# A change to a kernel

A Trainium2 kernel in Tile for eight cores. Each change is traced through the code before it is run; then its result is given, and at the end why.

## The inputs

From the reference program:

~~~python
kernel_name = 'mk_xattn_ffn_d2_seqx_r8_618804'
~~~

The reference program's inputs, by name, type and shape, before any split over the cores:

~~~text
x: bfloat16 [16, 128, 256]
ctx_2048: bfloat16 [16, 128, 256]
L0_xattn_Wh: bfloat16 [2, 128, 128]
L0_xattn_wg_w: bfloat16 [256, 256]
L0_xattn_wo_w: bfloat16 [256, 256]
L0_xattn_gn_gamma: bfloat16 [256]
L0_xattn_gn_beta: bfloat16 [256]
L0_ffn_w_gate: bfloat16 [256, 8]
L0_ffn_w1: bfloat16 [8, 256, 512]
L0_ffn_w3: bfloat16 [8, 256, 512]
L0_ffn_w2: bfloat16 [8, 512, 256]
L1_ffn_w_gate: bfloat16 [256, 64]
L1_ffn_w_shared_up: bfloat16 [256, 128]
L1_ffn_w_shared_down: bfloat16 [64, 256]
L1_ffn_w_up: bfloat16 [64, 256, 64]
L1_ffn_w_down: bfloat16 [64, 32, 256]
~~~

## The kernel

This version passes the check below.

~~~python
import math
from concourse import bass, mybir
from concourse.masks import make_identity
from concourse.kernels.custom_comms import mesh
F32 = mybir.dt.float32
BF = mybir.dt.bfloat16
I32 = mybir.dt.int32
ALU = mybir.AluOpType
ACT = mybir.ActivationFunctionType
AX = mybir.AxisListType
GROUPS = [list(range(8))]
EXP, SILU = frozenset({0}), frozenset({18})
TANH = frozenset({0, 18})
NBH = 6
TANH0, TANH1, SH0 = (2, 3), (), True
LAT = dict(TT=0.0, TV=0.2, TS=0.2, VV=0.13, VT=0.16, VS=0.13, VG=0.16, SS=0.14, SV=0.15, ST=0.17, SG=0.2, GG=0.11, GV=0.07, GS=0.1, DD=0.0)
OFFLOAD = [(b, x) for b in range(2) for x in range(1, 6)]
def input_shard_spec():
    return {}
class Bank:
    def __init__(self, kind):
        self.kind, self.ops, self.slot, self.tile, self.read = kind, [], None, None, {}
    def __getitem__(self, k):
        return (self, k)
    def f(self, lo, hi, rows=slice(None)):
        return self.tile[rows, lo:hi]
    def b(self, lo, hi):
        return self.tile[:, lo // 2:(hi + 1) // 2].bitcast(BF)
class Op:
    def __init__(self, seq, eng, cost, fn, pr, tset, delay):
        self.seq, self.eng, self.cost, self.fn, self.pr, self.tset, self.delay = seq, eng, cost, fn, pr, tset, delay
        self.deps, self.users, self.banks, self.start, self.end = {}, 0, [], None, None
class Plan:
    def __init__(self):
        self.ops, self.wr, self.rd, self.pr = [], {}, {}, 0.0
    def op(self, eng, cost, fn, r=(), w=(), tset=None, delay=0.0, pr=None, behind=()):
        o = Op(len(self.ops), eng if isinstance(eng, tuple) else (eng,), cost, fn, self.pr if pr is None else pr, tset, delay)
        for k in r:
            if k in self.wr:
                o.deps[self.wr[k]] = True
        for k in w:
            if k in self.wr:
                o.deps[self.wr[k]] = True
            for q in self.rd.get(k, ()):
                o.deps[q] = True
        for k in r:
            self.rd.setdefault(k, []).append(o)
        for k in w:
            self.wr[k], self.rd[k] = o, []
        for k in list(r) + list(w):
            b = k[0] if isinstance(k, tuple) and isinstance(k[0], Bank) else k
            if isinstance(b, Bank) and b not in o.banks:
                o.banks.append(b)
                b.ops.append(o)
        o.deps.pop(o, None)
        for d in behind:
            o.deps[d] = False
        o.name = [k for k in w if not isinstance(k, Bank)] or [k for k in r if not isinstance(k, Bank)]
        self.ops.append(o)
        return o
    def schedule(self):
        free = dict(T=0.8, V=0.8, S=1.6, G=1.2, D=0.0, B=0.0)
        table = 0
        slots = {"h": list(range(NBH)), "m": list(range(7, NBH - 2, -1))}
        owner = [None] * 8
        order, history = [], [[] for _ in range(8)]
        wait = {o: len(o.deps) for o in self.ops}
        users = {o: [] for o in self.ops}
        for o in self.ops:
            for d in o.deps:
                users[d].append(o)
        left = {}
        ready = [o for o in self.ops if not wait[o]]
        base = {o: {e: 0.0 for e in o.eng} for o in ready}
        def freed(s):
            u = owner[s]
            if u is None:
                return 0.0
            return None if left.get(u, len(u.ops)) else u.last + 0.12
        while ready:
            cands = []
            for o in ready:
                t0, pick = 0.0, []
                for b in o.banks:
                    if b.slot is None:
                        got = [(f, s) for s in slots[b.kind] if s not in [x for _, x in pick] for f in (freed(s),) if f is not None]
                        if not got:
                            t0 = None
                            break
                        f, s = min(got, key=lambda g: g[0])
                        t0 = max(t0, f)
                        pick.append((b, s))
                if t0 is None:
                    continue
                for e in o.eng:
                    t = max(t0, free[e], base[o][e])
                    if e in "VS":
                        other = "S" if e == "V" else "V"
                        for b in o.banks:
                            t = max(t, b.read.get(other, 0.0))
                    c = o.cost[e] if isinstance(o.cost, dict) else o.cost
                    sw = e == "S" and bool(o.tset) and table not in o.tset
                    if sw:
                        t = max(t, free[e] + 1.3)
                    cands.append((t + c, t, e, c, sw, o, pick))
            assert cands, "no operation can run"
            best = {}
            for c in cands:
                if c[5] not in best or c[:2] < best[c[5]][:2]:
                    best[c[5]] = c
            cands = list(best.values())
            first = min(cands, key=lambda c: (c[1], c[5].pr, c[5].seq))
            near = [c for c in cands if c[2] == first[2] and c[1] <= first[1] + (0.25 if first[2] != "D" else 0.0)]
            calm = [c for c in near if not c[4]]
            endt, t, e, c, sw, o, pick = min(calm or near, key=lambda c: (c[5].pr, c[5].seq))
            for b, s in pick:
                b.slot, owner[s] = s, b
                left[b], b.last, b.read = len(b.ops), 0.0, {}
                history[s].append(b)
            if sw:
                table = min(o.tset)
            o.start, o.where = t, e
            free[e] = t + c
            o.end = free[e] + o.delay
            for b in o.banks:
                b.read[e] = o.end + 0.13
                left[b] -= 1
                b.last = max(b.last, o.end)
            ready.remove(o)
            order.append(o)
            for u in users[o]:
                wait[u] -= 1
                if not wait[u]:
                    ready.append(u)
                    base[u] = {}
                    for x in u.eng:
                        m = 0.0
                        for d, real in u.deps.items():
                            lat = LAT.get(d.where + x, 0.2)
                            m = max(m, d.end + lat if real else d.start + 0.1)
                        base[u][x] = m
        assert len(order) == len(self.ops), "some operations never ran"
        self.history = history
        return sorted(order, key=lambda o: (o.start, o.seq))
    def idle(self, order, until, least):
        spans = [[(min(o.start for o in b.ops), max(o.end for o in b.ops)) for b in h] for h in self.history]
        t, gaps = 0.8, []
        for o in [o for o in order if o.where == "T"]:
            if o.start - t > least and o.start < until:
                for s in range(8):
                    if all(e + 0.3 < t or a > o.start - 0.01 for a, e in spans[s]):
                        gaps.append((t, o.start, s))
                        break
            t = o.start + o.cost
        return gaps
def kernel(tc, ins, outs):
    nc = tc.nc
    with (
        tc.sbuf_pool(name="cst", bufs=1) as cst,
        tc.sbuf_pool(name="wts", bufs=1) as wts,
        tc.sbuf_pool(name="act", bufs=1) as act,
        tc.psum_pool(name="ps", bufs=1) as ps,
        tc.manual_schedule(),
    ):
        _body(tc, nc, ins, outs[0], cst, wts, act, ps)
def _body(tc, nc, ins, out, cst, wts, act, ps):
    V, S, G, T = nc.vector, nc.scalar, nc.gpsimd, nc.tensor
    E = dict(V=V, S=S, G=G)
    P = Plan()
    op = P.op
    banks = [ps.tile([128, 512], F32, name=f"bank{i}") for i in range(8)]
    def mm(o, a, b, st, sp):
        return T.matmul(o, lhsT=a, rhs=b, start=st, stop=sp)
    def after(inst, dep, why):
        tc.add_manual_dep(
            inst.ins, dep.ins.name,
            mybir.DependencyInfo(mybir.DependencyClass.Sync, mybir.DependencyReason.DATA), reason=why,
        )
    def copy(e, o, i):
        if e == "S":
            S.copy(o, i)
        else:
            E[e].tensor_copy(o, i)
    def scaled(e, o, i, sc):
        if e == "S":
            S.activation(o, i, ACT.Identity, scale=sc)
        else:
            V.tensor_scalar(o, i, sc, None, ALU.mult)
    CP256 = dict(S=0.28, V=0.22)
    CP512 = dict(S=0.48, V=0.34)
    count = [0]
    def sb(shape, dt, pool=act):
        count[0] += 1
        return pool.tile(shape, dt, name=f"t{count[0]}")
    x_sb = sb([128, 2, 256], BF)
    c_sb = sb([128, 2, 256], BF)
    wh = sb([128, 2, 128], BF, wts)
    wg = sb([128, 2, 256], BF, wts)
    wo = sb([128, 2, 256], BF, wts)
    gam = sb([128, 2], BF, cst)
    bet = sb([128, 2], BF, cst)
    wga0 = sb([128, 2, 8], BF, wts)
    w1 = [sb([128, 2, 512], BF, wts) for e in range(8)]
    w3 = [sb([128, 2, 512], BF, wts) for e in range(8)]
    w2 = [sb([128, 4, 256], BF, wts) for e in range(8)]
    wga1 = sb([128, 2, 64], BF, wts)
    wsu = sb([128, 2, 128], BF, wts)
    wsd = sb([64, 256], BF, wts)
    wup = [sb([128, 16, 2, 64], BF, wts) for q in range(4)]
    wdn = sb([128, 16, 256], BF, wts)
    wur = sb([128, 2, 2, 16, 64], I32, wts)
    queue = [()]
    def load(t, src, cost, w, r=(), hold=None, eng="sync", now=False, **kw):
        def go(e):
            i = getattr(nc, eng).dma_start(out=t, in_=src, **kw)
            if hold:
                after(i, hold[0], "hold the weights behind the exchange of the scores")
        if now:
            go(None)
            go = lambda e: None
        queue[0] = [op("D", cost, go, r, [w], delay=1.2, behind=queue[0])]
    chunk = lambda a: a.rearrange("(c p) f -> p c f", p=128)
    pair = lambda a: a.rearrange("(p c) f -> p c f", c=2)
    nc.scalar.dma_start(out=wh[:], in_=ins["L0_xattn_Wh"][:, :, :].rearrange("h d e -> d h e"))
    spid = nc.sync.partition_id()
    for t, n in ((x_sb, "x"), (c_sb, "ctx_2048")):
        nc.sync.dma_start(out=t[:], in_=ins[n][:, :, :].rearrange("(b r) s d -> r s b d", b=2)[bass.ds(spid, 1)].rearrange("r s b d -> (r s) b d"))
    nc.sync.dma_start(out=wg[:], in_=chunk(ins["L0_xattn_wg_w"][:, :]))
    nc.sync.dma_start(out=wo[:], in_=chunk(ins["L0_xattn_wo_w"][:, :]))
    op("D", 0.01, lambda e: None, [], ["wh"], delay=2.75)
    op("D", 0.01, lambda e: None, [], ["x"], delay=3.62)
    op("D", 0.01, lambda e: None, [], ["c"], delay=3.95)
    op("D", 0.01, lambda e: None, [], ["wg", "wo"], delay=5.0)
    op("D", 0.01, lambda e: None, [], ["gb", "wga0"], delay=7.8)
    hold = [None]
    def load_c(e, r=(), h=None, part=("w1", "w3", "w2"), now=False):
        for n, t in (("w1", w1), ("w3", w3), ("w2", w2)):
            if n in part:
                load(t[e][:], chunk(ins["L0_ffn_" + n][e, :, :]), 0.79, (n, e), r, h, now=now)
    load_c(0, now=True)
    nc.sync.dma_start(out=gam[:], in_=ins["L0_xattn_gn_gamma"][:].rearrange("(c p) -> p c", p=128), allow_slow_non_contiguous=True)
    nc.sync.dma_start(out=bet[:], in_=ins["L0_xattn_gn_beta"][:].rearrange("(c p) -> p c", p=128), allow_slow_non_contiguous=True)
    nc.sync.dma_start(out=wga0[:], in_=chunk(ins["L0_ffn_w_gate"][:, :]))
    load_c(1, part=("w1", "w3"), now=True)
    every = sb([128, 8, 256], BF)
    cnts = [sb([128, 64], BF) for b in range(2)]
    ally = [sb([128, 8, 256], BF) for b in range(2)]
    dsts = {"a": every, "c0": cnts[0], "c1": cnts[1], "y0": ally[0], "y1": ally[1]}
    group = tc.collective(replica_groups=GROUPS, shared_outs=[d[:] for d in dsts.values()], sems=5)
    cc = group.__enter__()
    last = [()]
    def send(stream, src, key, wkey, pattern, wire, lat):
        def go(e):
            dst, sem = dsts[stream][:], cc.sems[list(dsts).index(stream)]
            inc = cc.remote_dma_broadcast_einops(dst, src, remote_sem=sem, repeat=pattern)
            cc.wait_inc(sem, inc, acquire=[dst])
        last[0] = [op("G", 0.1, go, [key], [("sent", stream)], delay=0.08, behind=last[0])]
        op("D" if stream[0] == "y" else "B", wire, lambda e: None, [("sent", stream)], [wkey], delay=lat)
    idb = sb([128, 128], BF, cst)
    make_identity(nc, idb[:])
    iop = sb([128, 1], F32, cst)
    G.iota(iop[:], pattern=[[1, 1]], base=0, channel_multiplier=1, allow_small_or_imprecise_dtypes=True)
    iof = sb([128, 128], F32, cst)
    G.iota(iof[:], pattern=[[1, 128]], base=0, channel_multiplier=0, allow_small_or_imprecise_dtypes=True)
    junk = sb([128, 256], BF, cst)
    V.memset(junk[:], 0.5)
    mhalf = sb([128, 2], F32, cst)
    V.memset(mhalf[:], -0.5)
    vpid = nc.vector.partition_id()
    e1 = sb([128, 2, 128], F32, cst)
    gt = sb([128, 2], F32, cst)
    gs = [1.0 - 2.0 ** (-5.0 - h) for h in range(2)]
    def stats(src, rkeys, mv, key):
        st = sb([128, 6], F32)
        op("V", 0.34, lambda e: V.bn_stats(st[:], src()), rkeys, [("st", key)])
        op("V", 0.07, lambda e: V.bn_aggr(mv, st[:]), [("st", key)], [("mv", key)])
    def rsqrt(dst, var, eps, n, rkeys, key, scale=1.0):
        op("V", 0.07, lambda e: V.tensor_scalar(dst, var, scale, eps, ALU.mult, ALU.add), rkeys, [("ve", key)])
        op("G", 0.34 + 0.16 * n, lambda e: G.tensor_tensor(dst, dst, mhalf[:, 0:n], ALU.pow), [("ve", key)], [("rs", key)])
    rs = sb([128, 2], F32, cst)
    gr = sb([128, 2], F32, cst)
    dm = sb([128, 2, 128], F32, cst)
    def gts(e):
        for h in range(2):
            S.activation(gt[:, h:h + 1], iop[:], ACT.Exp, scale=math.log(gs[h]))
    def e1s(e):
        for h in range(2):
            S.activation(e1[:, h, :], iof[:], ACT.Exp, scale=-math.log(gs[h]))
    def rss(e):
        V.reciprocal(rs[:], gt[:])
        for h in range(2):
            k = 1.0 / gs[h] - 1.0
            V.tensor_scalar(rs[:, h:h + 1], rs[:, h:h + 1], 128.0 / gs[h] / k, -128.0 / k, ALU.mult, ALU.add)
    P.pr = 0.5
    op("S", 0.2 + 1.3, gts, [], ["gt"])
    op("S", 0.4, e1s, [], ["e1"])
    op("V", 0.35, rss, ["gt"], ["rs_"])
    op("G", 0.68, lambda e: G.tensor_tensor(rs[:], rs[:], mhalf[:], ALU.pow), ["rs_"], ["rs"])
    op("V", 0.07, lambda e: V.tensor_tensor(gr[:], gt[:], rs[:], ALU.mult), ["gt", "rs"], ["gr"])
    for h in range(2):
        op("V", 0.2, lambda e, h=h: V.tensor_scalar(dm[:, h, :], e1[:, h, :], gr[:, h:h + 1], None, ALU.mult), ["gr", "e1"], [("dm", h)])
        op("G", 0.24, lambda e, h=h: G.affine_select(dm[:, h, :], dm[:, h, :], pattern=[[1, 128]], compare_op=ALU.is_ge, fill=0.0, base=0, channel_multiplier=-1), [], [("dm", h)])
    P.pr = -1.0
    whT = sb([128, 2, 128], BF)
    W2 = sb([128, 2, 128], BF)
    xn = sb([128, 2, 256], BF)
    xT = sb([128, 2, 2, 128], BF)
    cT = sb([128, 2, 2, 128], BF)
    K2 = sb([128, 2, 256], BF)
    part = sb([128, 256], BF)
    mv0 = sb([128, 2, 2], F32)
    rs0 = sb([128, 2], F32)
    def trans(src, rkey, dst, dkey, n, cost):
        p = Bank("m")
        def go(e):
            for k in range(n):
                T.transpose(p.b(k * 128, (k + 1) * 128), src(k), idb[:])
        op("T", 0.07 * n, go, [rkey], [p])
        op(("S", "V"), cost, lambda e: copy(e, dst, p.b(0, n * 128)), [p], [dkey])
    trans(lambda k: wh[:, k, :], "wh", whT[:].rearrange("p h t -> p (h t)"), "whT", 2, CP256)
    p = Bank("m")
    op("T", 0.14, lambda e, p=p: [mm(p.f(h * 128, (h + 1) * 128), whT[:, h, :], whT[:, h, :], True, True) for h in range(2)], ["whT"], [p])
    op(("S", "V"), CP256, lambda e, p=p: copy(e, W2[:].rearrange("p h t -> p (h t)"), p.f(0, 256)), [p], ["W2"])
    P.pr = -2.0
    for b in range(2):
        stats(lambda b=b: x_sb[:, b, :], ["x"], mv0[:, b, :], ("0", b))
        rsqrt(rs0[:, b:b + 1], mv0[:, b, 1:2], 1e-5, 1, [("mv", ("0", b))], ("0", b))
        op("V", 0.26, lambda e, b=b: V.tensor_scalar(xn[:, b, :], x_sb[:, b, :], mv0[:, b, 0:1], rs0[:, b:b + 1], ALU.subtract, ALU.mult), [("rs", ("0", b)), "x"], [("xn", b)])
    P.pr = -1.0
    trans(lambda k: c_sb[:, k % 2, (k // 2) * 128:(k // 2 + 1) * 128], "c", cT[:].rearrange("p h b t -> p (h b t)"), "cT", 4, CP512)
    for h in range(2):
        p = Bank("h")
        op("T", 0.14, lambda e, p=p, h=h: mm(p.f(0, 256), W2[:, h, :], cT[:, h].rearrange("p b t -> p (b t)"), True, True), ["W2", "cT"], [p])
        op(("S", "V"), dict(S=0.26, V=0.34), lambda e, p=p, h=h: copy(e, K2[:, h, :], p.f(0, 256)), [p], [("K2", h)])
    P.pr = -1.5
    p = [Bank("h"), Bank("h")]
    for b in range(2):
        op("T", 0.14, lambda e, p=p, b=b: [T.transpose(p[h].b(b * 128, (b + 1) * 128), xn[:, b, h * 128:(h + 1) * 128], idb[:]) for h in range(2)], [("xn", b)], [p[0][b], p[1][b]])
    for h in range(2):
        op(("S", "V"), CP256, lambda e, p=p, h=h: copy(e, xT[:, h].rearrange("p b t -> p (b t)"), p[h].b(0, 256)), [p[h][0], p[h][1]], [("xT", h)])
    p = Bank("m")
    for h in range(2):
        op("T", 0.14, lambda e, p=p, h=h: [mm(p.f(h * 128, (h + 1) * 128), K2[:, h, b * 128:(b + 1) * 128], xT[:, h, b, :], b == 0, b == 1) for b in range(2)], [("K2", h), ("xT", h)], [p[h]])
    def parts(e, p=p):
        hold[0] = V.tensor_tensor(part[:], p.f(0, 256), dm[:].rearrange("p h t -> p (h t)"), ALU.mult)
    op("V", 0.34, parts, [p[0], p[1], ("dm", 0), ("dm", 1)], ["part"])
    send("a", part[:], "part", "every", "R p f -> S p R f", 1.46, 0.12)
    op("D", 2.0, lambda e: None, ["part"], ["behind"])
    P.pr = 1.0
    tri = sb([128, 128], BF, cst)
    ones = sb([128, 16], BF, cst)
    oall = sb([128, 128], BF, cst)
    rtab = sb([128, 8], F32, cst)
    rmask = sb([128, 128], BF, cst)
    e8 = sb([128, 8], F32, cst)
    def consts(e):
        G.memset(tri[:], 1.0)
        G.affine_select(tri[:], tri[:], pattern=[[1, 128]], compare_op=ALU.is_ge, fill=0.0, base=0, channel_multiplier=-1)
        G.memset(ones[:], 1.0)
        G.memset(e8[:], math.exp(30.0))
        G.memset(oall[:], 1.0 / 16.0)
        G.memset(rtab[:], 1.0 / 16.0)
        G.affine_select(rtab[:], rtab[:], pattern=[[16, 8]], compare_op=ALU.is_gt, fill=0.0, base=0, channel_multiplier=-1)
    def rmasks(e):
        V.tensor_copy(rmask[:], rtab[:, bass.ds(vpid, 1)].to_broadcast([128, 128]))
    op("G", 1.02, consts, ["every"][:0] + ["part"], ["consts"])
    op("V", 0.2, rmasks, ["consts"], ["rmask"])
    vs = sb([128, 2, 2], F32)
    vf = sb([128, 2, 2, 128], F32)
    Vc = sb([128, 2, 2, 2, 128], BF)
    gamf = sb([128, 2], F32, cst)
    betf = sb([128, 2], F32, cst)
    WgT = sb([128, 2, 256], F32)
    WbT = sb([128, 2, 256], BF)
    xB = sb([128, 2, 256], F32)
    op("V", 0.14, lambda e: (V.tensor_copy(gamf[:], gam[:]), V.tensor_copy(betf[:], bet[:])), ["gb"], ["gbf"], pr=1.0)
    for b in range(2):
        p = Bank("m")
        op("T", 0.14, lambda e, p=p, b=b: [mm(p.f(h * 128, (h + 1) * 128), cT[:, h, b, :], wh[:, h, :], True, True) for h in range(2)], ["cT", "wh"], [p], pr=1.1 + b)
        for h in range(2):
            op("S", 0.25, lambda e, p=p, b=b, h=h: S.activation(vf[:, b, h, :], p.f(h * 128, (h + 1) * 128), ACT.Identity, accum_out=vs[:, b, h:h + 1]), [p], [("vf", b, h)], pr=1.1 + b)
            op("V", 0.07, lambda e, b=b, h=h: V.tensor_scalar(vs[:, b, h:h + 1], vs[:, b, h:h + 1], -1.0 / 256.0, None, ALU.mult), [("vf", b, h)], [("vs", b, h)], pr=1.1 + b)
            op("V", 0.2, lambda e, b=b, h=h: V.tensor_scalar(Vc[:, b, h, h, :], vf[:, b, h, :], vs[:, b, h:h + 1], None, ALU.add), [("vf", b, h), ("vs", b, h)], [("Va", b, h)], pr=1.1 + b)
            op("V", 0.14, lambda e, b=b, h=h: V.tensor_copy(Vc[:, b, h, 1 - h, :], vs[:, b, h:h + 1].to_broadcast([128, 128])), [("vs", b, h)], [("Vb", b, h)], pr=1.1 + b)
    Vk = lambda b: [(n, b, h) for n in ("Va", "Vb") for h in range(2)]
    for f in range(2):
        p = Bank("h")
        op("T", 0.22, lambda e, p=p, f=f: [mm(p.f(0, 256), wg[:, c, f * 128:(f + 1) * 128], xT[:, c].rearrange("p b t -> p (b t)"), c == 0, c == 1) for c in range(2)], [("xT", 0), ("xT", 1), "wg"], [p], pr=1.0)
        op("V", 0.39, lambda e, p=p, f=f: V.tensor_scalar(WgT[:, f, :], p.f(0, 256), 0.0, gamf[:, f:f + 1], ALU.max, ALU.mult), [p, "gbf"], [("WgT", f)], pr=1.0)
        op("V", 0.39, lambda e, p=p, f=f: V.tensor_scalar(WbT[:, f, :], p.f(0, 256), 0.0, betf[:, f:f + 1], ALU.max, ALU.mult), [p, "gbf"], [("WbT", f)], pr=1.2)
    for b in range(2):
        p = Bank("h")
        op("T", 0.28, lambda e, p=p, b=b: [mm(p.f(0, 256), WbT[:, f, b * 128:(b + 1) * 128], wo[:, f, :], f == 0, f == 1) for f in range(2)], [("WbT", 0), ("WbT", 1), "wo"], [p], pr=1.3 + b)
        op("V", 0.34, lambda e, p=p, b=b: V.tensor_tensor(xB[:, b, :], p.f(0, 256), x_sb[:, b, :], ALU.add), [p, "x"], [("xB", b)], pr=1.3 + b)
    sil = sb([128, 1], F32, cst)
    op("S", 0.06, lambda e: S.activation(sil[:], iop[:], ACT.Silu), [("vf", 1, 1), "e1"], ["sil"], tset=SILU, pr=1.5)
    ab = sb([128, 256], BF)
    AT = sb([128, 2, 128], BF)
    for h in range(2):
        hs_ = slice(h * 128, (h + 1) * 128)
        p = Bank("m")
        op("T", 0.53, lambda e, p=p, k=hs_: [mm(p.f(0, 128), idb[:], every[:, r, k], r == 0, r == 7) for r in range(8)], ["every"], [p], pr=0)
        op("S", 0.16, lambda e, p=p, k=hs_: S.activation(ab[:, k], p.f(0, 128), ACT.Abs), [p], [("ab", h)], pr=0)
        op("V", 0.1, lambda e, h=h, k=hs_: V.tensor_scalar(AT[:, h, :], ab[:, k], 1.0, None, ALU.max), [("ab", h)], [("AT", h)], pr=0)
    x1 = sb([128, 2, 256], F32)
    mvg = sb([128, 2, 2], F32)
    rsg = sb([128, 2], F32)
    x1T = [sb([128, 2, 128], BF) for b in range(2)]
    x1L = [sb([128, 2, 128], BF) for b in range(2)]
    x3T = [sb([128, 2, 128], BF) for b in range(2)]
    x3L = [sb([128, 2, 128], BF) for b in range(2)]
    def ln_q(b, n):
        mv = sb([128, 2], F32)
        r = sb([128, 1], F32)
        k = (n, b)
        stats(lambda: x1[:, b, :], [("x1", b)], mv[:], k)
        rsqrt(r[:], mv[:, 1:2], 256e-5, 1, [("mv", k)], k, 256.0)
        return mv, r
    def ln_head(b, n):
        mv = sb([128, 2], F32)
        r = sb([128, 1], F32)
        xc = sb([128, 256], F32)
        k = (n, b)
        stats(lambda: x1[:, b, :], [("x1", b)], mv[:], k)
        rsqrt(r[:], mv[:, 1:2], 1e-5, 1, [("mv", k)], k)
        op("V", 0.26, lambda e: V.tensor_scalar(xc[:], x1[:, b, :], mv[:, 0:1], None, ALU.subtract), [("x1", b), ("mv", k)], [("xc", k)])
        return xc, r
    def ln_hilo(b, n, xc, r, dT, dL, strided, kT, kL, prl):
        hi = sb([128, 256], BF)
        lo = sb([128, 256], BF)
        k = (n, b)
        view = (lambda t: lambda c: t[:].rearrange("p (d c) -> p c d", c=2)[:, c, :]) if strided else (lambda t: lambda c: t[:, c * 128:(c + 1) * 128])
        op(("V", "S"), dict(V=0.26, S=0.4), lambda e: scaled(e, hi[:], xc[:], r[:]), [("xc", k), ("rs", k)], [("hi", k)])
        trans(view(hi), ("hi", k), dT[:].rearrange("p c t -> p (c t)"), kT, 2, CP256)
        keep, P.pr = P.pr, prl
        op("V", 0.4, lambda e: V.scalar_tensor_tensor(lo[:], xc[:], r[:], hi[:], ALU.mult, ALU.subtract), [("xc", k), ("rs", k), ("hi", k)], [("lo", k)])
        trans(view(lo), ("lo", k), dL[:].rearrange("p c t -> p (c t)"), kL, 2, CP256)
        P.pr = keep
    wt0 = sb([128, 2, 8], F32)
    for b in range(2):
        P.pr = 0 if b == 0 else 2.2
        zT = sb([128, 2, 128], BF)
        p = Bank("m")
        op("T", 0.28, lambda e, p=p, b=b: [mm(p.f(0, 256), AT[:, h, :], Vc[:, b, h].rearrange("p h e -> p (h e)"), h == 0, h == 1) for h in range(2)], [("AT", 0), ("AT", 1)] + Vk(b), [p])
        sq = sb([128, 256], BF)
        op("S", 0.36, lambda e, p=p, b=b, sq=sq: S.activation(sq[:], p.f(0, 256), ACT.Square, accum_out=mvg[:, b, 0:1]), [p], [("mv", ("g", b))])
        rsqrt(rsg[:, b:b + 1], mvg[:, b, 0:1], 1e-3, 1, [("mv", ("g", b))], ("g", b), 1.0 / 256.0)
        p = Bank("h")
        op("T", 0.28, lambda e, p=p, b=b: [mm(p.f(h2 * 128, (h2 + 1) * 128), Vc[:, b, h, h2, :], AT[:, h, :], h == 0, h == 1) for h2 in range(2) for h in range(2)], [("AT", 0), ("AT", 1)] + Vk(b), [p])
        op("V", 0.34, lambda e, p=p, b=b, zT=zT: V.tensor_tensor(zT[:], p.f(0, 256).rearrange("p (f s) -> p f s", f=2), WgT[:, :, b * 128:(b + 1) * 128], ALU.mult), [p, ("WgT", 0), ("WgT", 1)], [("zT", b)])
        p = Bank("m")
        op("T", 0.28, lambda e, p=p, b=b, zT=zT: [mm(p.f(0, 256), zT[:, f, :], wo[:, f, :], f == 0, f == 1) for f in range(2)], [("zT", b), "wo"], [p])
        op("V", 0.4, lambda e, p=p, b=b: V.scalar_tensor_tensor(x1[:, b, :], p.f(0, 256), rsg[:, b:b + 1], xB[:, b, :], ALU.mult, ALU.add), [p, ("rs", ("g", b)), ("xB", b)], [("x1", b)])
        xc, r = ln_head(b, "l1")
        ln_hilo(b, "l1", xc, r, x1T[b], x1L[b], False, ("x1T", b), ("x1L", b), 1.0 if b == 0 else 2.3)
        P.pr = 1.0 if b == 0 else 2.3
        tl, m8, ex, sm = sb([128, 8], F32), sb([128, 8], F32), sb([128, 8], F32), sb([128, 1], F32)
        p = Bank("m")
        op("T", 0.1, lambda e, p=p, b=b: [mm(p.f(0, 8), t[:, c, :], wga0[:, c, :], i + c == 0, i + c == 2) for i, t in enumerate((x1T[b], x1L[b])) for c in range(2)], [("x1T", b), ("x1L", b), "wga0"], [p])
        op("S", 0.06, lambda e, p=p, tl=tl: S.activation(tl[:], p.f(0, 8), ACT.Tanh, scale=1.0 / 30.0), [p], [("tl", b)], tset=TANH)
        op("V", 0.08, lambda e, tl=tl, m8=m8: V.max(m8[:], tl[:]), [("tl", b)], [("m8", b)])
        op("V", 0.13, lambda e, tl=tl, m8=m8, ex=ex: V.tensor_scalar(ex[:], tl[:], m8[:, 0:1], None, ALU.subtract), [("tl", b), ("m8", b)], [("ex", b)])
        op("G", 1.62, lambda e, ex=ex: G.tensor_tensor(ex[:], e8[:], ex[:], ALU.pow), ["consts"], [("ex", b)])
        op("V", 0.08, lambda e, ex=ex, sm=sm: V.tensor_reduce(sm[:], ex[:], AX.X, ALU.add), [("ex", b)], [("sm", b)])
        op("V", 0.07, lambda e, sm=sm: V.reciprocal(sm[:], sm[:]), [], [("sm", b)])
        op("V", 0.14, lambda e, tl=tl, m8=m8, ex=ex: V.scalar_tensor_tensor(ex[:], tl[:], m8[:, 1:2], ex[:], ALU.is_ge, ALU.mult), [("tl", b), ("m8", b)], [("ex", b)])
        op("V", 0.13, lambda e, b=b, ex=ex, sm=sm: V.tensor_scalar(wt0[:, b, :], ex[:], sm[:], None, ALU.mult), [("ex", b), ("sm", b)], [("wt0", b)])
    go_on = ["behind"]
    load_c(1, go_on, hold, ("w2",))
    for e in range(2, 8):
        load_c(e, go_on)
    load(wga1[:], pair(ins["L1_ffn_w_gate"][:, :]), 0.18, "wga1", go_on)
    load(wsu[:], pair(ins["L1_ffn_w_shared_up"][:, :]), 0.2, "wsu", go_on)
    load(wsd[:], ins["L1_ffn_w_shared_down"][:, :], 0.1, "wsd", go_on)
    for q in range(4):
        load(wup[q][:], ins["L1_ffn_w_up"][q * 16:(q + 1) * 16, :, :].rearrange("e (p c) f -> p e c f", c=2), 2.91, ("wup", q), go_on)
    for g in range(2):
        load(wdn[g::2, :, :], ins["L1_ffn_w_down"][:, :, :].rearrange("e (j g) d -> g e j d", g=2)[g], 1.6, ("wdn", g), go_on)
    yts = [sb([128, 256], F32) for _ in range(2)]
    slh = [(sb([128, 512], BF), sb([128, 4, 128], BF)) for _ in range(8)]
    for b in range(2):
        for e8_ in range(8):
            P.pr = 2.0 if b == 0 else 4.0
            p1, p3 = Bank("h"), Bank("h")
            sl, hT = slh[e8_]
            ks, kh = ("sl", e8_), ("hT", e8_)
            for w, p, n in ((w1, p1, "w1"), (w3, p3, "w3")):
                def go(e, w=w, p=p, b=b, x=e8_):
                    for i in range(4):
                        for c in range(2):
                            mm(p.f(i * 128, (i + 1) * 128), w[x][:, c, i * 128:(i + 1) * 128], x1T[b][:, c, :], c == 0, c == 1)
                op("T", 0.53, go, [(n, e8_), ("x1T", b)], [p])
            op("S", 0.48, lambda e, p1=p1, sl=sl: S.activation(sl[:], p1.f(0, 512), ACT.Silu), [p1], [ks], tset=SILU)
            op("V", 0.6, lambda e, p3=p3, sl=sl, hT=hT: V.tensor_tensor(hT[:].rearrange("p i t -> p (i t)"), p3.f(0, 512), sl[:], ALU.mult), [p3, ks], [kh])
            p = Bank("m")
            op("T", 0.53, lambda e, p=p, hT=hT, x=e8_: [mm(p.f(0, 256), hT[:, i, :], w2[x][:, i, :], i == 0, i == 3) for i in range(4)], [kh, ("w2", e8_)], [p], pr=P.pr + 0.1)
            if (b, e8_) in OFFLOAD:
                yt = yts[e8_ % 2]
                op("S", 0.36, lambda e, p=p, b=b, x=e8_, yt=yt: S.activation(yt[:], p.f(0, 256), ACT.Identity, scale=wt0[:, b, x:x + 1]), [p, ("wt0", b)], [("yt", e8_ % 2)], pr=P.pr + 0.05)
                op("G", 0.68, lambda e, b=b, yt=yt: G.tensor_tensor(x1[:, b, :], x1[:, b, :], yt[:], ALU.add), [("yt", e8_ % 2)], [("x1", b)])
            else:
                op("V", 0.4, lambda e, p=p, b=b, x=e8_: V.scalar_tensor_tensor(x1[:, b, :], p.f(0, 256), wt0[:, b, x:x + 1], x1[:, b, :], ALU.mult, ALU.add), [p, ("wt0", b)], [("x1", b)])
    mk = sb([128, 2, 64], BF)
    lgs = sb([128, 1, 64], F32)
    wr = sb([128, 2, 64], F32)
    cnt = [sb([16, 64], BF) for b in range(2)]
    hh = [sb([128, 16, 128], BF) for b in range(2)]
    t2 = [sb([128, 16, 128], BF) for b in range(2)]
    hs = [sb([64, 128], BF) for b in range(2)]
    wvT = [sb([128, 128], BF) for b in range(2)]
    yos = [sb([128, 256], BF) for b in range(2)]
    logit = [None]
    def stage_d(b):
        P.pr = 3.0 if b == 0 else 0.5
        mv, r = ln_q(b, "l2")
        q = sb([128, 256], BF)
        op("V", 0.32, lambda e: V.tensor_scalar(q[:], x1[:, b, :], mv[:, 0:1], r[:], ALU.subtract, ALU.mult), [("x1", b), ("mv", ("l2", b)), ("rs", ("l2", b))], [("q", b)])
        mx, sm = sb([128, 2], F32), sb([128, 2], F32)
        at, cs = sb([128, 2, 256], BF), sb([128, 2, 128], BF)
        p = [Bank("m"), Bank("m")]
        for c in range(2):
            op("T", 0.14, lambda e, c=c: mm(p[c].f(0, 256), c_sb[:, b, c * 128:(c + 1) * 128], q[:], True, True), [("q", b), "c"], [p[c]])
            op("V", 0.33, lambda e, c=c: V.tensor_reduce(mx[:, c:c + 1], p[c].f(0, 256), AX.X, ALU.max, negate=True), [p[c]], [("mx", b, c)])
        for c in range(2):
            op("S", 0.45, lambda e, c=c: S.activation(at[:, c, :], p[c].f(0, 256), ACT.Exp, bias=mx[:, c:c + 1], accum_out=sm[:, c:c + 1]), [p[c], ("mx", b, c)], [("at", b, c)], tset=EXP)
            op("V", 0.07, lambda e, c=c: V.reciprocal(sm[:, c:c + 1], sm[:, c:c + 1]), [("at", b, c)], [("sm2", b, c)])
            op(("V", "S"), dict(V=0.16, S=0.29), lambda e, c=c: scaled(e, cs[:, c, :], cT[:, c, b, :], sm[:, c:c + 1]), [("sm2", b, c), "cT"], [("cs", b, c)])
        p2 = Bank("m")
        for c in range(2):
            op("T", 0.14, lambda e, c=c: mm(p2.f(0, 256), cs[:, c, :], at[:, c, :], c == 0, c == 1), [("cs", b, c), ("at", b, c)], [p2])
        op("V", 0.34, lambda e: V.tensor_tensor(x1[:, b, :], p2.f(0, 256), x1[:, b, :], ALU.add), [p2], [("x1", b)])
        xc3, r3 = ln_head(b, "l3")
        ln_hilo(b, "l3", xc3, r3, x3T[b], x3L[b], True, ("x3T", b), ("x3L", b), P.pr)
        p3 = Bank("m")
        m8 = sb([128, 8], F32)
        op("T", 0.1, lambda e: [mm(p3.f(0, 64), t[:, c, :], wga1[:, c, :], i + c == 0, i + c == 2) for i, t in enumerate((x3T[b], x3L[b])) for c in range(2)], [("x3T", b), ("x3L", b), "wga1"], [p3])
        op("V", 0.14, lambda e: V.max(m8[:], p3.f(0, 64)), [p3], [("m8b", b)])
        op("V", 0.16, lambda e: V.tensor_scalar(mk[:, b, :], p3.f(0, 64), m8[:, 5:6], None, ALU.is_ge), [p3, ("m8b", b)], [("mk", b)])
        p4 = Bank("m")
        op("T", 0.05, lambda e: mm(p4.f(0, 64, slice(0, 16)), ones[:], mk[:, b, :], True, True), [("mk", b), "consts"], [p4])
        op("V", 0.13, lambda e: V.tensor_copy(cnt[b][:], p4.f(0, 64, slice(0, 16))), [p4], [("cnt", b)])
        send(f"c{b}", cnt[b][:], ("cnt", b), ("cnts", b), "R p f -> S (R p) f", 0.1, 0.12)
        if b == 0:
            op("S", 0.1, lambda e: S.copy(lgs[:, b, :], p3.f(0, 64)), [p3, ("mk", b)], [("lgs", b)])
        else:
            logit[0] = p3
    def weights_e(b):
        sg, sm = sb([128, 64], F32), sb([128, 1], F32)
        order = [("sl", 7)] if b == 0 else [("at", 1, 0), ("at", 1, 1)]
        op("S", 0.15, lambda e: S.activation(sg[:], lgs[:, b, :] if b == 0 else logit[0].f(0, 64), ACT.Exp, scale=-1.0), [("lgs", b) if b == 0 else logit[0], ("mk", b)] + order, [("sg", b)], tset=EXP)
        op("V", 0.1, lambda e: V.tensor_scalar(sg[:], sg[:], 1.0, None, ALU.add), [], [("sg", b)])
        op("V", 0.47, lambda e: V.reciprocal(sg[:], sg[:]), [], [("sg", b)])
        op("V", 0.14, lambda e: V.scalar_tensor_tensor(wr[:, b, :], sg[:], 1.0, mk[:, b, :], ALU.mult, ALU.mult, accum_out=sm[:]), [("sg", b), ("mk", b)], [("wr", b)])
        op("V", 0.07, lambda e: V.reciprocal(sm[:], sm[:]), [("wr", b)], [("sm3", b)])
        op("V", 0.16, lambda e: V.tensor_scalar(wr[:, b, :], wr[:, b, :], sm[:], None, ALU.mult), [("sm3", b)], [("wr", b)])
    def valid_e(b):
        wv = sb([128, 64, 2], BF)
        p, q = Bank("m"), Bank("m")
        def go(e):
            mm(p.f(0, 64), tri[:], mk[:, b, :], True, False)
            if b == 1:
                mm(p.f(0, 64), oall[:], cnts[0][:], False, False)
            mm(p.f(0, 64), rmask[:], cnts[b][:], False, True)
        op("T", 0.1, go, [("mk", b), ("cnts", b), ("cnts", 0), "rmask", "consts"], [p])
        op("V", 0.2, lambda e: V.scalar_tensor_tensor(
            wv[:], p.f(0, 64).unsqueeze(2).to_broadcast([128, 64, 2]), 128.5,
            wr[:, b, :].unsqueeze(2).to_broadcast([128, 64, 2]), ALU.is_lt, ALU.mult), [p, ("wr", b)], [("wv", b)])
        op("T", 0.07, lambda e: mm(q.f(0, 128), wv[:].rearrange("p e r -> p (e r)"), idb[:], True, True), [("wv", b)], [q])
        op(("S", "V"), 0.17, lambda e: copy(e, wvT[b][:], q.f(0, 128)), [q], [("wvT", b)])
    def permute(q):
        for c in range(2):
            op(("G", "V"), dict(G=1.02, V=0.34), lambda e, c=c: E[e].tensor_copy(
                wur[:, c, :, :, q * 16:(q + 1) * 16].rearrange("p k j e -> p (k j) e"),
                wup[q][:].rearrange("p e c f -> p (e c f)").bitcast(I32).rearrange("p (e c m) -> p c m e", e=16, c=2)[:, c]), [("wup", q)], [("wur", q, c)])
    def up_e(b, u, tanh):
        pp = [Bank("h"), Bank("h")]
        for k in range(2):
            def go(e, k=k):
                for jj in range(4):
                    for c in range(2):
                        mm(pp[k].f(jj * 128, (jj + 1) * 128), wur[:, c, k, u * 4 + jj, :].bitcast(BF), x3T[b][:, c, :], c == 0, c == 1)
            op("T", 0.53, go, [("x3T", b)] + [("wur", q, c) for q in range(4) for c in range(2)], [pp[k]])
        sl = sb([128, 512], BF)
        o = t2[b][:, u * 4:u * 4 + 4, :].rearrange("p j t -> p (j t)")
        if tanh:
            th = sb([128, 512], F32)
            op("S", 0.48, lambda e: S.activation(th[:], pp[0].f(0, 512), ACT.Tanh, scale=0.5), [pp[0]], [("th", b, u)], tset=TANH)
            op("V", 0.6, lambda e: V.scalar_tensor_tensor(sl[:], th[:], 1.0, pp[0].f(0, 512), ALU.add, ALU.mult), [("th", b, u), pp[0]], [("sle", b, u)])
            op("V", 0.6, lambda e: V.scalar_tensor_tensor(o, sl[:], 0.5, pp[1].f(0, 512), ALU.mult, ALU.mult), [("sle", b, u), pp[1]], [("t2", b, u)])
        else:
            op("S", 0.48, lambda e: S.activation(sl[:], pp[0].f(0, 512), ACT.Silu), [pp[0]] + ([("sg", 1)] if b == 1 else []), [("sle", b, u)], tset=SILU)
            op("V", 0.6, lambda e: V.tensor_tensor(o, pp[1].f(0, 512), sl[:], ALU.mult), [("sle", b, u), pp[1]], [("t2", b, u)])
    def shared_e(b, tanh):
        p = Bank("h")
        op("T", 0.28, lambda e: [mm(p.f(k * 128, (k + 1) * 128, slice(0, 64)), wsu[:, c, k * 64:(k + 1) * 64], x3T[b][:, c, :], c == 0, c == 1) for k in range(2) for c in range(2)], [("x3T", b), "wsu"], [p])
        sl = sb([64, 128], BF)
        g, y = (lambda: p.f(128, 256, slice(0, 64))), (lambda: p.f(0, 128, slice(0, 64)))
        if tanh:
            th = sb([64, 128], F32)
            op("S", 0.16, lambda e: S.activation(th[:], g(), ACT.Tanh, scale=0.5), [p], [("ths", b)], tset=TANH)
            op("V", 0.2, lambda e: V.scalar_tensor_tensor(sl[:], th[:], 1.0, g(), ALU.add, ALU.mult), [("ths", b), p], [("sls", b)])
            op("V", 0.2, lambda e: V.scalar_tensor_tensor(hs[b][:], sl[:], 0.5, y(), ALU.mult, ALU.mult), [("sls", b), p], [("hs", b)])
        else:
            op("S", 0.16, lambda e: S.activation(sl[:], g(), ACT.Silu), [p] + ([("sg", 1)] if b == 1 else []), [("sls", b)], tset=SILU)
            op("V", 0.2, lambda e: V.tensor_tensor(hs[b][:], y(), sl[:], ALU.mult), [("sls", b), p], [("hs", b)])
    def down_e(b):
        p = Bank("m")
        op("T", 0.14, lambda e: mm(p.f(0, 256), hs[b][:], wsd[:], True, False), [("hs", b), "wsd", ("wvT", b)], [p])
        for u in range(4):
            op(("V", "G") if b == 0 else "V", dict(V=0.34, G=1.12), lambda e, u=u: E[e].tensor_tensor(
                hh[b][:, u * 4:u * 4 + 4, :], t2[b][:, u * 4:u * 4 + 4, :], wvT[b][:].unsqueeze(1).to_broadcast([128, 4, 128]), ALU.mult),
                [("t2", b, u), ("wvT", b)], [("hh", b, u)])
            op("T", 0.53, lambda e, u=u: [mm(p.f(0, 256), hh[b][:, j, :], wdn[:, j, :], False, j == 15) for j in range(u * 4, u * 4 + 4)], [("hh", b, u), ("wdn", 0), ("wdn", 1)], [p])
        op("V", 0.34, lambda e: V.tensor_tensor(yos[b][:], p.f(0, 256), x1[:, b, :], ALU.add), [p, ("x1", b)], [("yo", b)], pr=7.0)
        send(f"y{b}", yos[b][:], ("yo", b), ("ally", b), "R p f -> S p R f", 1.46, 1.35)
        op("D", 1.56, lambda e: nc.sync.dma_start(out=out[b * 8:(b + 1) * 8, :, :].rearrange("n s d -> s n d"), in_=ally[b][:]), [("ally", b)], [("out", b)], delay=1.35)
    stage_d(0)
    P.pr = 5.0
    for q in range(4):
        permute(q)
    stage_d(1)
    P.pr = 0.9
    weights_e(0)
    valid_e(0)
    P.pr = 6.0
    for u in range(4):
        up_e(0, u, u in TANH0)
    shared_e(0, SH0)
    P.pr = 6.2
    down_e(0)
    P.pr = 1.0
    weights_e(1)
    P.pr = 6.4
    for u in range(4):
        up_e(1, u, u in TANH1)
    shared_e(1, False)
    P.pr = 1.0
    valid_e(1)
    P.pr = 6.6
    down_e(1)
    order = P.schedule()
    for hist in P.history:
        for b in hist:
            b.tile = banks[b.slot]
    def filler(lo, hi, slot):
        each = 0.16 if lo > 5.0 else 0.215
        for _ in range(int((hi - lo - 0.15) / each)):
            mm(banks[slot][:, 0:256], junk[:, 0:128], junk[:], True, True)
    work = [(o.start, 1, o.seq, lambda o=o: o.fn(o.where)) for o in order]
    work += [(lo + 0.01, 0, i, lambda lo=lo, hi=hi, s=s: filler(lo, hi, s)) for i, (lo, hi, s) in enumerate(P.idle(order, 70.0, 0.4))]
    for *_, go in sorted(work, key=lambda t: t[:3]):
        go()
    group.__exit__(None, None, None)
~~~

## The check

Each version is built for the chip and then run in the instruction-level simulator with its race detector on. The run must end, and the outputs must be finite and agree with the reference within bounds. A version can fail by a data race, a semaphore race, a deadlock, NaN or inf, wrong values, a read of memory that it has not written, or a refusal by the build. The simulator fills memory that was never written with NaN and refuses most reads of bytes that still belong to an earlier tile. Tile gives a tile its slot at its first write; tiles of one tag take their slots in the order in which the code first writes them, while other ready work may be reordered; a deadlock over slots is found when the kernel is built. The race detector takes semaphore waits and drains, with what follows from them, as order. Queue order serves between TensorE's matmuls and transposes, except in the row-tile case below; on another engine it does not order a compute instruction's write after an earlier compute instruction's read, whatever the distance. It also counts as data races, when nothing orders them, two engines on one PSUM bank and 32-partition quadrant, reads included; two matmuls from different row tiles of one tiling mode into one bank and quadrant; and two Pool instructions in which different Q7 cores both read or both write the same 16 partitions, the cores being counted from each operand's start partition. A wait on an engine's compute instruction covers its earlier compute instructions. Most reads of SBUF or PSUM bytes last written under another tensor's name are refused, padding included.

## Change 1, to the kernel above

~~~diff
--- before.py
+++ after.py
@@ -1,7 +1,7 @@
 import math
 from concourse import bass, mybir
 from concourse.masks import make_identity
-from concourse.kernels.custom_comms import mesh
+from concourse.replica_groups import PhysicalAddress, get_dma_mask_from_physical, logical_to_physical_core_id
 F32 = mybir.dt.float32
 BF = mybir.dt.bfloat16
 I32 = mybir.dt.int32
@@ -247,8 +247,21 @@
     ally = [sb([128, 8, 256], BF) for b in range(2)]
     dsts = {"a": every, "c0": cnts[0], "c1": cnts[1], "y0": ally[0], "y1": ally[1]}
     group = tc.collective(replica_groups=GROUPS, shared_outs=[d[:] for d in dsts.values()], sems=5)
-    cc = group.__enter__()
     last = [()]
+    def to_first(b):
+        sem = cc.sems[list(dsts).index(f"y{b}")]
+        for arm in tc.SwitchCoreId([mybir.EngineType.Pool]):
+            rank = arm.logical % 8
+            def address(r):
+                phys = logical_to_physical_core_id(arm.logical - rank + r, arm.node_id_4)
+                return PhysicalAddress.from_phys(phys, node_id=arm.node_id_4)
+            def mask(r):
+                return get_dma_mask_from_physical(address(r).phys, address(0).phys)
+            if rank == 0:
+                cc.wait_inc(sem, sum(mask(r).bit_count() for r in range(1, 8)), acquire=[ally[b][:]])
+            else:
+                to = address(0)
+                cc.remote_dma(ally[b][:, rank, :], ally[b][:, 0, :], remote_sem=sem, pid=to.pnc, routing_id=to.rid, dma_engine_mask=mask(rank))
     def send(stream, src, key, wkey, pattern, wire, lat):
         def go(e):
             dst, sem = dsts[stream][:], cc.sems[list(dsts).index(stream)]
@@ -266,6 +279,9 @@
     V.memset(junk[:], 0.5)
     mhalf = sb([128, 2], F32, cst)
     V.memset(mhalf[:], -0.5)
+    for t in ally:
+        V.memset(t[:].rearrange("p r f -> p (r f)").bitcast(F32), 0.0)
+    cc = group.__enter__()
     vpid = nc.vector.partition_id()
     e1 = sb([128, 2, 128], F32, cst)
     gt = sb([128, 2], F32, cst)
@@ -508,7 +524,6 @@
     t2 = [sb([128, 16, 128], BF) for b in range(2)]
     hs = [sb([64, 128], BF) for b in range(2)]
     wvT = [sb([128, 128], BF) for b in range(2)]
-    yos = [sb([128, 256], BF) for b in range(2)]
     logit = [None]
     def stage_d(b):
         P.pr = 3.0 if b == 0 else 0.5
@@ -611,8 +626,9 @@
                 hh[b][:, u * 4:u * 4 + 4, :], t2[b][:, u * 4:u * 4 + 4, :], wvT[b][:].unsqueeze(1).to_broadcast([128, 4, 128]), ALU.mult),
                 [("t2", b, u), ("wvT", b)], [("hh", b, u)])
             op("T", 0.53, lambda e, u=u: [mm(p.f(0, 256), hh[b][:, j, :], wdn[:, j, :], False, j == 15) for j in range(u * 4, u * 4 + 4)], [("hh", b, u), ("wdn", 0), ("wdn", 1)], [p])
-        op("V", 0.34, lambda e: V.tensor_tensor(yos[b][:], p.f(0, 256), x1[:, b, :], ALU.add), [p, ("x1", b)], [("yo", b)], pr=7.0)
-        send(f"y{b}", yos[b][:], ("yo", b), ("ally", b), "R p f -> S p R f", 1.46, 1.35)
+        op("V", 0.34, lambda e: V.tensor_tensor(ally[b][:, 0, :], p.f(0, 256), x1[:, b, :], ALU.add), [p, ("x1", b)], [("yo", b)], pr=7.0)
+        last[0] = [op("G", 0.3, lambda e: to_first(b), [("yo", b)], [("sent", f"y{b}")], delay=0.08, behind=last[0])]
+        op("D", 0.3, lambda e: None, [("sent", f"y{b}")], [("ally", b)], delay=1.6)
         op("D", 1.56, lambda e: nc.sync.dma_start(out=out[b * 8:(b + 1) * 8, :, :].rearrange("n s d -> s n d"), in_=ally[b][:]), [("ally", b)], [("out", b)], delay=1.35)
     stage_d(0)
     P.pr = 5.0
~~~

### Trace

1. Hunks in order.
   - Imports: `mesh` goes; `PhysicalAddress`, `get_dma_mask_from_physical` and `logical_to_physical_core_id` come in.
   - `group.__enter__()` moves down, and `to_first(b)` is added. It touches semaphore `y{b}` and `ally[b]`.
   - Two Vector memsets of `ally[0]` and `ally[1]` are added, followed by the enter.
   - `yos` goes (two [128, 256] BF tiles).
   - In `down_e` the sum is written to `ally[b][:, 0, :]`. The `send` of `y{b}` becomes a Pool op calling `to_first(b)`, plus a modelled D op. The output DMA is unchanged.

2. Names. `mesh` is used nowhere in the printed kernel, so losing it is harmless. `to_first` uses `cc` before it is assigned in the text, but only its body does, and it runs when the sorted `work` list is emitted, long after `cc = group.__enter__()`. `send` uses `cc` in the same way. `yos` has no remaining reader. The signatures of the imported helpers are not printed.

3. Memsets. `ally[b]` is [128, 8, 256] BF, which is 2048 elements per partition. The rearranged view bitcast to F32 is [128, 1024], and Vector may write SBUF in fp32. The bytes are written under the tile's own name, so slots that no peer fills hold zeros and not NaN. Space falls by two 512-byte tiles, so no sum is needed.

4. Can a peer's remote write into core 0 land before core 0's memset? The enter now stands after both memsets and lists `ally[0]` and `ally[1]` in `shared_outs`, so any readiness signal from the group depends on those tiles in their memset state. Its implementation is not printed. The move places it on the right side of the writes, and the peers' sends come after tens of microseconds of work and after exchanges `a`, `c0` and `c1`, each of which needs core 0's part. Core 0's Vector stream issues the memsets before the instruction that writes its `part`. No unordered pair shows here.

5. New Vector write: `V.tensor_tensor(ally[b][:, 0, :], p.f(0, 256), x1[:, b, :], ALU.add)`. One input is in PSUM and one in SBUF, and the output is bf16 in SBUF; that is legal. On core 0 the peers write `ally[b][:, rank, :]` for rank 1 to 7. Per partition, slot 0 is bytes 0 to 511, slot 1 is 512 to 1023, and slot 7 is 3584 to 4095. These are disjoint, so the local sum and the remote data do not meet.

6. Send by hand.
   - Rank 1, b = 0: source `ally[0][:, 0, :]`, destination `ally[0][:, 1, :]` on the core of `address(0)`, semaphore `y0`, engines `mask(1)`.
   - Rank 4: the same source slot, destination slot 4, `mask(4)`.
   - Rank 7: destination slot 7, `mask(7)`.
   - Rank 0 sends nothing.

   The source is produced by the Vector sum. The Pool op names `("yo", b)` as an input, and Tile sees the tile read, so the wait is generated. Nothing writes slot 0 again, so the remote DMA's read has no later writer.

7. Semaphore count. Rank 0 waits for `sum(mask(r).bit_count() for r in range(1, 8))`, and each sender uses the same `mask(rank)` with the same two physical addresses. If each engine of the mask adds one, the wait equals the full total: with masks of n1 to n7 bits it needs n1+...+n7, and no proper subset of senders reaches that. The Trainium skill describes each participating engine of an ordinary DMA as posting a +1 after its own data; for a remote DMA with a mask the increment is inside `remote_dma`, which is not printed. `y0` and `y1` use separate entries of `cc.sems`, so batches cannot mix. No second meeting of the wait is visible.

8. Can Pool on core 0 block something its peers need? The chain `last[0]` puts the sends in the order a, c0, c1, y0, y1, because `stage_d(1)` is built before `down_e(0)`. Core 0's wait for y0 therefore follows its c1 send. A peer's y0 needs `cnts[0]` only. The y1 wait needs the peers' y1, which depend on c1, already sent. No cycle arises.

9. Output DMA on core 0: `in_=ally[b][:]` reads all eight slots. Slot 0 comes from Vector; slots 1 to 7 are covered by `acquire=[ally[b][:]]`. The result for b = 0 is rows 0 to 7 of `out`, each with its owner's y. Core 0 is right.

10. Output DMA on rank 3, b = 0. It is not guarded by rank: `nc.sync.dma_start(out=out[b * 8:(b + 1) * 8, ...], in_=ally[b][:])` runs on every core. What do the eight slots hold there? Slot 0 has rank 3's own y. Slots 1 to 7 have the memset's 0.0, since every remote write goes to `address(0)` and the arm for rank 3 receives nothing.
    - `out[0]` on rank 3 is the row that belongs to sequence 3: x was loaded with `(b r) s d` at `spid`, so batch 0 is row 3.
    - `out[1]` to `out[7]` are zero, `out[3]` included.

    Before the change, the broadcast pattern `R p f -> S p R f` gave each core all eight parts in rank order. So seven of the eight cores now write finite but wrong outputs, for both values of b.

11. Is that output compared? The kernel is handed `outs[0]` on each core, and `input_shard_spec` returns an empty dictionary, so nothing printed marks the output as sharded or as belonging to one core. The check says that the outputs must agree with the reference. Which cores' outputs it takes is not printed. The zero fill is in keeping with an author who expects only core 0 to be read, and that keeps a pass possible.

12. Weighing. Races, count, order, operand rules and first writes all close on the printed lines, as far as those lines go. The one defect certain on every schedule is step 10: ranks 1 to 7 store their own part in row 0 of each half and zeros in the other rows. The forecast is finite, wrong values, with a pass left open only if core 0's output alone is compared. In that case the riskiest access is the remote write into `ally[b][:, rank, :]`, closed by the full-total `wait_inc` with its acquire.

Verdict before the run: it gives wrong values (chance of passing: 42 in 100).

### Result

The version passed the check.

## Why change 1 passed

A near version read memory that it had not written, or went out of bounds:

~~~text
concourse.bass_interp.WorkerFailure: Worker process crashed during simulation: 2 (exit code 1), 3 (exit code 1), 4 (exit code 1), 5 (exit code 1), 6 (exit code 1), 7 (exit code 1), 8 (exit code 1)
Worker 2 raised RuntimeError: Attempt to read data for sbuf tensor t45_175 (id: 50) accessed memory that's partially uninitialized
(The other workers' errors are in this exception's `raised`, and on stderr.)
~~~

From that version to this one:

~~~diff
--- before.py
+++ after.py
@@ -248,5 +248,4 @@
     dsts = {"a": every, "c0": cnts[0], "c1": cnts[1], "y0": ally[0], "y1": ally[1]}
     group = tc.collective(replica_groups=GROUPS, shared_outs=[d[:] for d in dsts.values()], sems=5)
-    cc = group.__enter__()
     last = [()]
     def to_first(b):
@@ -281,4 +280,7 @@
     mhalf = sb([128, 2], F32, cst)
     V.memset(mhalf[:], -0.5)
+    for t in ally:
+        V.memset(t[:].rearrange("p r f -> p (r f)").bitcast(F32), 0.0)
+    cc = group.__enter__()
     vpid = nc.vector.partition_id()
     e1 = sb([128, 2, 128], F32, cst)
~~~

The easiest place to break is the output DMA, which no rank test guards: every core reads `in_=ally[b][:]`, all eight slots. On ranks 1 to 7 only `ally[b][:, 0, :]` is produced, because every `cc.remote_dma` goes to `address(0)`.

The near version had no memset of `ally`, and workers 2 to 8 crashed. Worker 2 names `t45_175`, and counting the `sb` calls makes tile 45 `ally[0]`. Worker 1, likely core 0, is absent: peers fill its slots 1 to 7. The added `V.memset(t[:].rearrange("p r f -> p (r f)").bitcast(F32), 0.0)` writes those bytes under the same tile's name. The rule, that reading unwritten memory fails, comes from the check and the message.

`cc = group.__enter__()` now follows the memsets, with both tiles in `shared_outs`. That likely keeps peers' writes from meeting core 0's memset; memsets after the enter were not run.

On core 0 the output DMA waits through `acquire=[ally[b][:]]` for the sum of the senders' mask bits. By a settled tool fact, the arms that announce nothing are padded at the join to the largest total, so ranks 1 to 7 do not hang.

Ranks 1 to 7 still store zeros. The pass implies that these outputs do not decide the comparison; the comparing code is not printed.

On a chip. No chip run of this version is shown, and a pass in the simulator leaves that open.

The trace in hindsight. Step 10 reads the contents correctly: `in_=ally[b][:]` on rank 3 stores its own part and seven zero slots. The error came in weighing it. Step 11 admitted that the compared cores are not printed, yet step 12 ranked this as the certain fault, assuming that all eight outputs are compared. The printed hints pointed the other way: `to_first`, `rank == 0` as the sole receiver, and zeros that serve only to make an otherwise unneeded read legal.

Step 8 treats `cc.wait_inc` as holding Pool. By default it executes nothing; later accesses to the `acquire=` buffers wait, here the output DMA. No step asked what ranks 1 to 7 wait for after the join.

Step 4 leans partly on "tens of microseconds of work", which is no order between cores. Its exchange `a` is one: core 0's `part` follows the memsets on Vector, a wait on it covers them, and every peer's y needs `every`. Step 4 is wrong to add c1 for y0, which reads `cnts[0]` and not `cnts[1]`. Step 8's "needs `cnts[0]` only" in turn leaves out `every`. What the enter itself orders is not printed. Steps 3 and 9 hold.

To carry over. When a broadcast becomes a gather to one core, check that every core which still reads the whole buffer has written all of it before that read, and settle which core's output is compared before counting the others' contents as a fault.
